# A change to a kernel

A Trainium2 kernel in raw Bass. Each change is traced through the code before it is run; then its result is given, and at the end why.

## The inputs

From the reference program:

~~~python
kernel_name = 'mk_vit_tower_d1_tok_img256_r4_9e0397'
~~~

The reference program's inputs, by name, type and shape:

~~~text
x: float32 [64, 128, 64, 3]
L0_tok_ln0_g: float32 [192]
L0_tok_ln0_b: float32 [192]
L0_tok_ln1_g: float32 [128]
L0_tok_ln1_b: float32 [128]
L0_tok_conv1_w: float32 [128, 128, 5, 3]
L0_tok_conv1_b: float32 [128]
L0_tok_conv2_w: float32 [128, 128, 5, 2]
L0_tok_conv2_b: float32 [128]
L0_tok_conv3_w: float32 [256, 128, 5, 2]
L0_tok_conv3_b: float32 [256]
L0_tok_out_w: float32 [128, 64]
L0_tok_out_b: float32 [64]
L0_attn_wqv_w: float32 [1536, 64]
L0_attn_wqv_b: float32 [1536]
L0_attn_wk: float32 [8, 64]
L0_attn_fanin_w: float32 [64, 64]
L0_attn_fanin_b: float32 [64]
L0_ffn_router_w: float32 [32, 64]
L0_ffn_router_b: float32 [32]
L0_ffn_W1: float32 [32, 64, 16]
L0_ffn_b1: float32 [32, 16]
L0_ffn_W2: float32 [32, 16, 64]
L0_ffn_b2: float32 [32, 64]
~~~

## The kernel

This version passes the check below. Parts that the changes do not touch are left out, as marked.

~~~python
from contextlib import ExitStack
import concourse.bass as bass
from concourse import mybir
F32 = mybir.dt.float32
BF16 = mybir.dt.bfloat16
ALU = mybir.AluOpType
ACT = mybir.ActivationFunctionType
AX = mybir.AxisListType
T = 128
J = 64
LAT = 64
HEADS = 8
HW = HEADS * LAT
E, HID = 32, 16
EPS = 1e-5
SB = 16
CHUNKS = T // SB
RING = 4
SLOTS = 2 * CHUNKS * HEADS
NOT_CHOSEN = -1e30
SHARED = [(2, 5), (1, 5), (2, 5), (1, 5), (2, 5), (1, 5), (2, 5), (0, 2, 4, 6)]
assert len(SHARED) == CHUNKS
A_BATCH = sum(len(x) for x in SHARED)
A_PAIR = 2 * A_BATCH
D_PAIR = SLOTS - A_PAIR
PLACES = 3
LEVELS = 6
def shared(slot):
    c, h = slot // HEADS % CHUNKS, slot % HEADS
    return h in SHARED[c]
D_BEFORE = [sum(not shared(x) for x in range(s)) for s in range(SLOTS + 1)]
A_BEFORE = [sum(shared(x) for x in range(s)) for s in range(SLOTS + 1)]
class Steps:
    def __init__(self, names):
        self.names = names.split()
    def after(self, n, name):
        return n * len(self.names) + (self.names.index(name) + 1)
TOK_PE = Steps("conv1 conv2 conv3 turn out")
TOK_ACT = Steps("relu1 relu2 relu3a relu3b turned")
LN = "stat{0}0 stat{0}1 wait{0} aggr{0}0 aggr{0}1 eps{0} "
LN_APPLY = "gain{0}0 gain{0}1 shift{0}0 shift{0}1 "
TOK_DVE = Steps("".join(LN.format(x) + LN_APPLY.format(x) for x in "abc") + LN.format("d") + "norm0 norm1 h")
TOK_POOL = Steps("rstda rstdb rstdc rstdd")
NORM_DVE = Steps("stat0 stat1 wait aggr0 aggr1 eps x0 x1")
NORM_POOL = Steps("rstd hx")
NORM_PE = Steps("turn")
NORM_ACT = Steps("turned0 turned")
HAND_ACT = Steps("xT hx")
K_POOL = Steps("k rest1 part3")
K_ACT = Steps("part1 part2 kTa kTb")
K_PE = Steps("kTa kTb")
Q_PE = Steps("q")
Q_ACT = Steps("qpart1 qpart2")
Q_DVE = Steps("qrest1")
Q_POOL = Steps("qpart3")
AT_PE = Steps("vf vb turna turnb pv")
AT_ACT = Steps("vf vb exp0 exp1 exp2 exp3 exp4 exp5 exp6 exp7 scale0 scale1 scale2 scale3 scale4 scale5 scale6 scale7 turneda turnedb tanh")
AT_DVE = Steps("den rden gate")
EX_PE = Steps("fan turn route turnoh hida hidb out back")
EX_DVE = Steps("h2 stat0 stat1 wait aggr0 aggr1 eps x0 x1 max eq rev max2 noh result")
EX_POOL = Steps("rstd")
EX_ACT = Steps("turned0 turned noh oh relua relub relu0 relu")
KQ_AT = dict(k=0, part1=11, rest1=12, part2=24, part3=25, kTa=44, kTb=46, q=12, qpart1=13, qrest1=14, qpart2=15, qpart3=16)
AT_AT = dict(vf=2, vb=4, exp=8, den=17, scale=18, turna=22, turnb=25, pv=28, tanh=36)
SECOND = 66
EX_AT = dict(fan=39, h2=40, rstd=41, x=50, turn=52, route=55, pick=56, turnoh=58, hida=61, hidb=63, out=66, back=72)
NORM_AT = dict(stat=20, rstd=21, x=32, turn=42, hx=45)
HAND_AT = dict(xT=34, hx=44)
TOK_AT = dict(a=2, conv1=14, b=31, conv2=42, c=54, conv3=65, d=87, turn=99, out=102, root=1, gap=9)
def vit_tower(nc, a, out):
    PAIRS = a["x"].shape[0] // 2
    x_v = a["x"].rearrange("b t f -> t b f")
    out_v = out.rearrange("b t w -> t b w")
    with ExitStack() as ctx:
        def sb(name, shape, dt=F32):
            return ctx.enter_context(nc.sbuf_tensor(name, shape, dt))
        def sem(name):
            return ctx.enter_context(nc.semaphore(name))
        ident = sb("ident", [T, T])
# ... lines 80 to 102 left out
        half = sb("half", [T, 2])
# ... lines 104 to 118 left out
        rstd = {k: sb("rstd" + k, [T, 2]) for k in "abcdne"}
# ... lines 120 to 125 left out
        k = sb("k", [T, HEADS, 2, 32])
        kparts = sb("kparts", [T, HEADS, 2, 3, 32], BF16)
        kT = sb("kT", [T, 2, HEADS, 2, T], BF16)
        qrest = sb("qrest", [T, HW])
        qparts = sb("qparts", [T, 2, 3, HW], BF16)
        flat = sb("flat", [T, RING, SB, HW], BF16)
        absd = sb("absd", [T, 2, 2, 2, SB, 32])
        S = sb("S", [T, 2, HEADS, T])
        P = sb("P", [T, HEADS, T])
        PT = sb("PT", [T, HEADS, T])
        den = sb("den", [T, HEADS])
        den1 = sb("den1", [T, HEADS])
        rden = sb("rden", [T, HEADS])
        v = sb("v", [T, 2, HW])
        th = sb("th", [T, T])
        gT = sb("gT", [T, 2, T])
        h2 = sb("h2", [T, 2, LAT])
        x2 = sb("x2", [T, 2, LAT])
        xa = sb("xa", [T, 2 * T])
        top = sb("top", [T, 2])
# ... lines 146 to 153 left out
        psU = ctx.enter_context(nc.psum_tensor("psU", [T, PLACES, 2, SB, 32], F32))
        psC = ctx.enter_context(nc.psum_tensor("psC", [T, 512], F32))
        psZ = ctx.enter_context(nc.psum_tensor("psZ", [T, 512], F32))
# ... lines 157 to 159 left out
        zeroed = sem("zeroed")
        x_in = sem("x_in")
        stored = sem("stored")
        flat_in = [sem(f"flat_in{n}") for n in range(RING)]
        d_made = sem("d_made")
        d_done = sem("d_done")
        a_made = sem("a_made")
        a_abs = sem("a_abs")
        a_tree = sem("a_tree")
        tok_pe, tok_act, tok_dve, tok_pool = (sem("tok_" + e) for e in ("pe", "act", "dve", "pool"))
        norm_pe, norm_act, norm_dve, norm_pool = (sem("norm_" + e) for e in ("pe", "act", "dve", "pool"))
        hand_act = sem("hand_act")
        keys_pe, keys_act, keys_pool = (sem("keys_" + e) for e in ("pe", "act", "pool"))
        queries_pe, queries_act, queries_dve, queries_pool = (sem("queries_" + e) for e in ("pe", "act", "dve", "pool"))
        at_pe, at_act, at_dve = (sem("at_" + e) for e in ("pe", "act", "dve"))
# ... lines 175 to 185 left out
        READY = 18
        LOADED = 16 * (len(weights) + len(parts_of))
# ... lines 188 to 204 left out
            def load_x(p):
                sp.wait_ge(tok_dve, TOK_DVE.after(p - 1, "gaina1"))
                sp.dma_start(xin[:, :, :], x_v[:, bass.ds(2 * p, 2), :]).then_inc(x_in, 16)
# ... lines 208 to 234 left out
        def _(pe):
            bank = [None]
            def take_bank(reader, value):
                if bank[0] is not None:
                    pe.wait_ge(*bank[0])
                bank[0] = (reader, value)
            def unit(i, slot):
                b, c, hd = slot // 64, slot // HEADS % CHUNKS, slot % HEADS
                if slot % 64 == 0:
                    pe.wait_ge(keys_act, K_ACT.after(2 * i + b, "kTb"))
                if hd == 0:
                    pe.wait_ge(flat_in[c % RING], 48 * (4 * i + (slot // HEADS) // RING + 1))
                if slot % 64 == 64 - RING * HEADS and not (isinstance(i, int) and 2 * i + b + 1 == 2 * PAIRS):
                    pe.wait_ge(queries_pool, Q_POOL.after(2 * i + b + 1, "qpart3"))
                if slot >= PLACES:
                    before, j = slot - PLACES, i
                else:
                    before, j = max(s for s in range(SLOTS) if s % PLACES == slot), i - 1
                if isinstance(j, int) and j < 0:
                    pass
                elif shared(before):
                    pe.wait_ge(a_abs, A_PAIR * j + A_BEFORE[before + 1])
                else:
                    pe.wait_ge(d_done, D_PAIR * j + D_BEFORE[before + 1])
                dst, made = psU[:, slot % PLACES], a_made if shared(slot) else d_made
                for hf in range(2):
                    lo = hd * LAT + hf * 32
                    mm = nc.tensor.matmul(dst[:, hf], kT[0:99, b, hd, hf, :],
                                          flat[0:99, c % RING, :, lo:lo + 32], start=True, stop=True)
                mm.then_inc(made, 1)
            def tok(p, slot):
                n = slot - TOK_AT["conv1"]
                if 0 <= n < 15:
                    dy, m = n // 3, n % 3
                    dx, o, w0, wn = ((1, 0, 0, 3), (0, 1, 0, 2), (2, 0, 1, 2))[m]
                    if n == 0:
                        pe.wait_ge(tok_dve, TOK_DVE.after(p, "shifta1"))
                        if not (isinstance(p, int) and p == 0):
                            pe.wait_ge(tok_dve, TOK_DVE.after(p - 1, "h"))
                    o_v = psC[:, 0:6 * J].rearrange("p (b j w) -> p b j w", b=2, w=3)
                    mm = nc.tensor.matmul(o_v[:, :, :, o:o + wn], w1[:, 3 * dy + dx, :],
                                          c1in[:, :, dy:dy + J, w0:w0 + wn], start=(n == 0), stop=(n == 14))
                    if n == 14:
                        mm.then_inc(tok_pe, 1)
                n = slot - TOK_AT["conv2"]
                if 0 <= n < 10:
                    if n == 0:
                        pe.wait_ge(tok_act, TOK_ACT.after(p, "relu1"))
                        pe.wait_ge(tok_dve, TOK_DVE.after(p, "shiftb1"))
                    dy, dx = n // 2, n % 2
                    mm = nc.tensor.matmul(psC[:, 0:4 * J].rearrange("p (b j w) -> p b j w", b=2, w=2),
                                          w2[:, n, :], c2in[:, :, dy:dy + J, dx:dx + 2],
                                          start=(n == 0), stop=(n == 9))
                    if n == 9:
                        mm.then_inc(tok_pe, 1)
                n = slot - TOK_AT["conv3"]
                if 0 <= n < 20:
                    if n == 0:
                        pe.wait_ge(tok_act, TOK_ACT.after(p, "relu2"))
                        pe.wait_ge(tok_dve, TOK_DVE.after(p, "shiftc1"))
                    hf, m = n // 10, n % 10
                    dy, dx = m // 2, m % 2
                    mm = nc.tensor.matmul(psC[:, hf * T:hf * T + T].rearrange("p (b j) -> p b j", b=2),
                                          w3[:, m, hf * T:hf * T + T], c3in[:, :, dy:dy + J, dx],
                                          start=(m == 0), stop=(m == 9))
                    if n == 19:
                        mm.then_inc(tok_pe, 1)
                if slot == TOK_AT["turn"]:
                    pe.wait_ge(tok_act, TOK_ACT.after(p, "relu3b"))
                    pe.wait_ge(tok_dve, TOK_DVE.after(p, "norm1"))
                    for b in range(2):
                        mm = nc.tensor.transpose(psC[:, b * T:b * T + T], resn[:, b, :], ident[:, :])
                    mm.then_inc(tok_pe, 1)
                if slot == TOK_AT["out"]:
                    pe.wait_ge(tok_act, TOK_ACT.after(p, "turned"))
                    for b in range(2):
                        mm = nc.tensor.matmul(psC[:, b * LAT:b * LAT + LAT], resT[:, b, :], wout[:, :],
                                              start=True, stop=True)
                    mm.then_inc(tok_pe, 1)
# ... lines 314 to 319 left out
            def kq(p, b, slot):
                g = 2 * p + b
                for n, name in enumerate(("kTa", "kTb")):
                    if slot == KQ_AT[name]:
                        take_bank(keys_act, K_ACT.after(g, name))
                        pe.wait_ge(keys_pool, K_POOL.after(g, "part3"))
                        for m in range(8):
                            mm = nc.tensor.transpose(
                                psZb[0:96, m * T:m * T + T],
                                kparts[:, 4 * n + m // 2, m % 2, :, :].rearrange("p a w -> p (a w)"), ident_b[:, :])
                        mm.then_inc(keys_pe, 1)
                if slot == KQ_AT["q"]:
                    take_bank(queries_dve, Q_DVE.after(g, "qrest1"))
                    pe.wait_ge(norm_act, NORM_ACT.after(p, "turned"))
                    nc.tensor.matmul(psZ[:, :], x1T[0:65, b * T:b * T + T], wqv[0:65, 0:HW],
                                     start=True, stop=True).then_inc(queries_pe, 1)
            def attend(p, b, slot):
                g = 2 * p + b
                for n, name in enumerate(("vf", "vb")):
                    if slot == AT_AT[name]:
                        take_bank(at_act, AT_ACT.after(g, name))
                        pe.wait_ge(hand_act, HAND_ACT.after(p, "xT"))
                        nc.tensor.matmul(psZ[:, :], x1T_late[0:65, b * T:b * T + T],
                                         wqv[0:65, (1 + n) * HW:(2 + n) * HW],
                                         start=True, stop=True).then_inc(at_pe, 1)
                for n, name in enumerate(("turna", "turnb")):
                    if slot == AT_AT[name]:
                        take_bank(at_act, AT_ACT.after(g, ("turneda", "turnedb")[n]))
                        pe.wait_ge(at_act, AT_ACT.after(g, ("scale3", "scale7")[n]))
                        for m in range(4):
                            mm = nc.tensor.transpose(psZ[:, m * T:m * T + T], P[:, 4 * n + m, :], ident[:, :])
                        mm.then_inc(at_pe, 1)
                n = slot - AT_AT["pv"]
                if 0 <= n < HEADS:
                    if n == 0:
                        take_bank(at_dve, AT_DVE.after(g, "gate"))
                        pe.wait_ge(at_act, AT_ACT.after(g, "turnedb"))
                    nc.tensor.matmul(psZ[0:LAT, 0:T], v[:, 1, n * LAT:n * LAT + LAT], P[:, n, :],
                                     start=(n == 0), stop=False)
                    mm = nc.tensor.matmul(psZ[0:LAT, 0:T], v[:, 0, n * LAT:n * LAT + LAT], PT[:, n, :],
                                          start=False, stop=(n == HEADS - 1))
                    if n == HEADS - 1:
                        mm.then_inc(at_pe, 1)
            def experts(p, slot):
                if slot == EX_AT["fan"]:
                    take_bank(ex_dve, EX_DVE.after(p, "h2"))
                    pe.wait_ge(at_dve, AT_DVE.after(2 * p + 1, "gate"))
                    for b in range(2):
                        mm = nc.tensor.matmul(psZ[:, b * LAT:b * LAT + LAT], gT[0:65, b, :], wfan[0:65, :],
                                              start=True, stop=True)
                    mm.then_inc(ex_pe, 1)
                if slot == EX_AT["turn"]:
                    take_bank(ex_act, EX_ACT.after(p, "turned"))
                    pe.wait_ge(ex_dve, EX_DVE.after(p, "x1"))
                    nc.tensor.transpose(psZ[:, 0:T], x2[:, :, :].rearrange("p b w -> p (b w)"),
                                        ident[:, :]).then_inc(ex_pe, 1)
                if slot == EX_AT["route"]:
                    take_bank(ex_dve, EX_DVE.after(p, "eq"))
                    for b in range(2):
                        mm = nc.tensor.matmul(psZ[:, b * E:b * E + E], xa[0:65, b * T:b * T + T], wroute[0:65, :],
                                              start=True, stop=True)
                    mm.then_inc(ex_pe, 1)
                if slot == EX_AT["turnoh"]:
                    take_bank(ex_act, EX_ACT.after(p, "oh"))
                    pe.wait_ge(ex_dve, EX_DVE.after(p, "noh"))
                    for b in range(2):
                        mm = nc.tensor.transpose(psZ[0:E, b * T:b * T + T], noh[:, b, :], ident[:, :])
                    mm.then_inc(ex_pe, 1)
                for n, name in enumerate(("hida", "hidb")):
                    if slot == EX_AT[name]:
                        take_bank(ex_act, EX_ACT.after(p, ("relua", "relub")[n]))
                        for m in range(2):
                            q = 2 * n + m
                            mm = nc.tensor.matmul(psZ[:, m * 256:m * 256 + 256], we1[:, q * T:q * T + T], xa[:, :],
                                                  start=True, stop=True)
                        mm.then_inc(ex_pe, 1)
                if slot == EX_AT["out"]:
                    take_bank(ex_act, EX_ACT.after(p, "relu"))
                    for q in range(4):
                        nc.tensor.matmul(psZ[0:LAT, 0:256], we2[:, q, :], hT[:, q, :], start=(q == 0), stop=False)
                    nc.tensor.matmul(psZ[0:LAT, 0:256], be2[:, :], ohT[:, :], start=False,
                                     stop=True).then_inc(ex_pe, 1)
                if slot == EX_AT["back"]:
                    take_bank(ex_dve, EX_DVE.after(p, "result"))
                    nc.tensor.transpose(psZ[:, 0:2 * LAT], fT[:, :], ident[:, :]).then_inc(ex_pe, 1)
            def prologue():
                pe.wait_ge(loaded, LOADED)
# ... lines 407 to 414 left out
                    tok(1, s)
            def iteration(i, late=True, tokens=True, ahead=True):
                if not isinstance(i, int) or i > 0:
                    if KQ_AT["kTb"] > AT_AT["pv"]:
                        bank[0] = (keys_act, K_ACT.after(2 * i, "kTb"))
                    else:
                        bank[0] = (at_dve, AT_DVE.after(2 * i - 2, "gate"))
                for s in range(SLOTS):
                    unit(i, s)
                    if late:
                        attend(i - 1, 1, s)
                    kq(i, 1, s)
                    if late:
# ... lines 428 to 435 left out
            def epilogue():
                for s in range(SLOTS):
                    attend(PAIRS - 1, 1, s)
                    experts(PAIRS - 1, s)
            program(pe, prologue, iteration, epilogue)
        @block.scalar
        def _(act):
            def unit(i, slot):
                if not shared(slot):
                    return
                n = A_BEFORE[slot]
                act.wait_ge(a_made, A_PAIR * i + n + 1)
                if n % 2 == 0 and not (isinstance(i, int) and i == 0 and n < 4):
                    act.wait_ge(a_tree, LEVELS * (A_BATCH * i + n // 2 - 1))
                nc.scalar.activation(absd[:, n // 2 % 2, n % 2], psU[:, slot % PLACES], ACT.Abs).then_inc(a_abs, 1)
            def tok(p, slot):
                if slot == TOK_AT["conv1"] + 15:
                    act.wait_ge(tok_pe, TOK_PE.after(p, "conv1"))
                    nc.scalar.activation(y1[:, :, :], psC[:, 0:6 * J].rearrange("p (b f) -> p b f", b=2), ACT.Relu,
                                         bias=b1[:, 0:1]).then_inc(tok_act, 1)
                if slot == TOK_AT["conv2"] + 10:
                    act.wait_ge(tok_pe, TOK_PE.after(p, "conv2"))
                    nc.scalar.activation(y2[:, :, :], psC[:, 0:4 * J].rearrange("p (b f) -> p b f", b=2), ACT.Relu,
                                         bias=b2[:, 0:1]).then_inc(tok_act, 1)
                if slot == TOK_AT["conv3"] + 20:
                    act.wait_ge(tok_pe, TOK_PE.after(p, "conv3"))
                    for hf in range(2):
                        nc.scalar.activation(res[:, :, hf * J:hf * J + J],
                                             psC[:, hf * T:hf * T + T].rearrange("p (b j) -> p b j", b=2), ACT.Relu,
                                             bias=b3[:, hf:hf + 1]).then_inc(tok_act, 1)
                if slot == TOK_AT["turn"] + 1:
                    act.wait_ge(tok_pe, TOK_PE.after(p, "turn"))
                    nc.scalar.activation(resT[:, :, :], psC[:, 0:2 * T].rearrange("p (b t) -> p b t", b=2),
                                         ACT.Identity, bias=ln1b_col[:, 0:1], scale=ln1g_col[:, 0:1])\
                        .then_inc(tok_act, 1)
            def norm(p, slot):
                if slot == NORM_AT["turn"] + 1:
                    act.wait_ge(norm_pe, NORM_PE.after(p, "turn"))
                    if not (isinstance(p, int) and p == 0):
                        act.wait_ge(hand_act, HAND_ACT.after(p - 1, "xT"))
                    for b in range(2):
                        nc.scalar.activation(x1T[0:LAT, b * T:b * T + T], psZ[b * LAT:b * LAT + LAT, 0:T],
                                             ACT.Copy).then_inc(norm_act, 1)
            def hand(p, slot):
                if slot == HAND_AT["xT"]:
# ... lines 481 to 489 left out
            def kq(p, b, slot):
# ... lines 491 to 497 left out
                for n, name in enumerate(("kTa", "kTb")):
                    if slot == KQ_AT[name] + 1:
                        act.wait_ge(keys_pe, K_PE.after(g, name))
                        if not (isinstance(p, int) and p == 0):
                            act.wait_ge(d_made, D_PAIR * (p - 1) + D_BEFORE[64 * (b + 1)])
                        nc.scalar.activation(kT[0:96, b, 4 * n:4 * n + 4, :, :].rearrange("p h a t -> p (h a t)"),
                                             psZb[0:96, 0:8 * T], ACT.Copy).then_inc(keys_act, 1)
                if slot == KQ_AT["qpart1"]:
                    act.wait_ge(queries_pe, Q_PE.after(g, "q"))
                    if not (isinstance(p, int) and p == 0):
                        act.wait_ge(flat_in[RING - 1], 48 * (4 * (p - 1) + 2 * b + 2))
                        act.wait_ge(flat_in[RING - 2], 48 * (4 * (p - 1) + 2 * b + 2))
                        act.wait_ge(flat_in[RING - 3], 48 * (4 * (p - 1) + 2 * b + 2))
                        act.wait_ge(flat_in[RING - 4], 48 * (4 * (p - 1) + 2 * b + 2))
                    nc.scalar.activation(qparts[:, b, 0, :], psZ[:, :], ACT.Copy).then_inc(queries_act, 1)
                if slot == KQ_AT["qpart2"]:
                    act.wait_ge(queries_dve, Q_DVE.after(g, "qrest1"))
                    nc.scalar.activation(qparts[:, b, 1, :], qrest[:, :], ACT.Copy).then_inc(queries_act, 1)
            def attend(p, b, slot):
                g = 2 * p + b
                for n, name in enumerate(("vf", "vb")):
                    if slot == AT_AT[name] + 1:
                        act.wait_ge(at_pe, AT_PE.after(g, name))
                        nc.scalar.activation(v[:, n, :], psZ[:, :], ACT.Copy).then_inc(at_act, 1)
                n = slot - AT_AT["exp"]
                if 0 <= n < HEADS:
                    if n == 0:
                        act.wait_ge(d_done, D_PAIR * p + D_BEFORE[64 * (b + 1)])
                        act.wait_ge(a_tree, LEVELS * (A_BATCH * p + A_BATCH // 2 * (b + 1)))
                    nc.scalar.activation(P[:, n, :], S[:, b, n, :], ACT.Exp, scale=-1.0 / 8.0,
                                         accum_out=den[:, n:n + 1]).then_inc(at_act, 1)
                n = slot - AT_AT["scale"]
                if 0 <= n < HEADS:
                    if n == 0:
                        act.wait_ge(at_dve, AT_DVE.after(g, "rden"))
                    nc.scalar.activation(P[:, n, :], P[:, n, :], ACT.Copy, scale=rden[:, n:n + 1]).then_inc(at_act, 1)
                for n, name in enumerate(("turna", "turnb")):
                    if slot == AT_AT[name] + 1:
                        act.wait_ge(at_pe, AT_PE.after(g, name))
                        nc.scalar.activation(PT[:, 4 * n:4 * n + 4, :].rearrange("p h t -> p (h t)"), psZ[:, :],
                                             ACT.Copy).then_inc(at_act, 1)
                if slot == AT_AT["tanh"]:
                    act.wait_ge(at_pe, AT_PE.after(g, "pv"))
                    if not (isinstance(g, int) and g == 0):
                        act.wait_ge(at_dve, AT_DVE.after(g - 1, "gate"))
                    nc.scalar.activation(th[0:LAT, :], psZ[0:LAT, 0:T], ACT.Tanh, scale=0.851).then_inc(at_act, 1)
            def experts(p, slot):
                if slot == EX_AT["turn"] + 1:
                    act.wait_ge(ex_pe, EX_PE.after(p, "turn"))
                    for b in range(2):
                        nc.scalar.activation(xa[0:LAT, b * T:b * T + T], psZ[b * LAT:b * LAT + LAT, 0:T],
                                             ACT.Copy).then_inc(ex_act, 1)
                if slot == EX_AT["turnoh"] + 1:
                    act.wait_ge(ex_pe, EX_PE.after(p, "turnoh"))
                    nc.scalar.activation(xa[96:128, :], psZ[0:E, 0:2 * T], ACT.Copy).then_inc(ex_act, 1)
                    nc.scalar.activation(ohT[0:E, :], psZ[0:E, 0:2 * T], ACT.Identity, bias=one[0:E, 0:1],
                                         scale=-1.0).then_inc(ex_act, 1)
                for n, name in enumerate(("hida", "hidb")):
                    if slot == EX_AT[name] + 1:
                        act.wait_ge(ex_pe, EX_PE.after(p, name))
                        nc.scalar.activation(hT[:, 2 * n:2 * n + 2, :].rearrange("p a t -> p (a t)"), psZ[:, :],
                                             ACT.Relu).then_inc(ex_act, 1)
                if slot == EX_AT["out"] + 1:
                    act.wait_ge(ex_pe, EX_PE.after(p, "out"))
                    for b in range(2):
                        nc.scalar.activation(fT[b * LAT:b * LAT + LAT, :], psZ[0:LAT, b * T:b * T + T],
                                             ACT.Relu).then_inc(ex_act, 1)
# ... lines 565 to 597 left out
        def _(dve):
            def unit(i, slot):
                if shared(slot):
                    return
                b, c, hd = slot // 64, slot // HEADS % CHUNKS, slot % HEADS
                n = D_BEFORE[slot]
                if slot % 64 == 0 and not (isinstance(i, int) and i == 0):
                    dve.wait_ge(at_act, AT_ACT.after(2 * i + b - 2, "exp7"))
                dve.wait_ge(d_made, D_PAIR * i + n + 1)
                nc.vector.tensor_reduce(S[:, b, hd, SB * c:SB * c + SB],
                                        psU[:, slot % PLACES].rearrange("p a s w -> p s a w"), AX.XY, ALU.add,
                                        apply_absolute_value=True).then_inc(d_done, 1)
            def stats(x, name, sm, after):
                for b in range(2):
                    nc.vector.bn_stats(st[name][:, b, :], x[:, b, :]).then_inc(sm, 1)
                dve.wait_ge(sm, after("stat1"))
                nc.vector.memset(spare[:, :], 0.0).then_inc(sm, 1)
                for b in range(2):
                    nc.vector.bn_aggr(mv[name][:, b, :], st[name][:, b, :]).then_inc(sm, 1)
                dve.wait_ge(sm, after("aggr1"))
                nc.vector.tensor_scalar_add(ve[name][:, :], mv[name][:, :, 1], EPS).then_inc(sm, 1)
            def affine(x, name, g, bb, dst, n, p):
                for b in range(2):
                    nc.vector.scalar_tensor_tensor(lt[:, b, 0:n], x[:, b, :], mv[name][:, b, 0:1], g[:, :],
                                                   ALU.subtract, ALU.mult).then_inc(tok_dve, 1)
                dve.wait_ge(tok_pool, TOK_POOL.after(p, "rstd" + name))
                for b in range(2):
                    dve.wait_ge(tok_dve, TOK_DVE.after(p, f"gain{name}{b}"))
                    nc.vector.scalar_tensor_tensor(dst[:, b, 2:2 + J, :].rearrange("p j w -> p (j w)"),
                                                   lt[:, b, 0:n], rstd[name][:, b:b + 1], bb[:, :],
                                                   ALU.mult, ALU.add).then_inc(tok_dve, 1)
            def tok(p, slot):
                def after(name):
                    return lambda s: TOK_DVE.after(p, s[:-1] + name + s[-1])
                if slot == TOK_AT["a"]:
                    dve.wait_ge(x_in, 16 * (p + 1))
                    if not (isinstance(p, int) and p == 0):
                        dve.wait_ge(tok_dve, TOK_DVE.after(p - 1, "h"))
                    stats(xin, "a", tok_dve, after("a"))
                if slot == TOK_AT["a"] + TOK_AT["gap"]:
                    affine(xin, "a", ln0g, ln0b, c1in, 3 * J, p)
                if slot == TOK_AT["b"]:
                    dve.wait_ge(tok_act, TOK_ACT.after(p, "relu1"))
                    stats(y1, "b", tok_dve, after("b"))
                if slot == TOK_AT["b"] + TOK_AT["gap"]:
                    affine(y1, "b", ln0g, ln0b, c2in, 3 * J, p)
                if slot == TOK_AT["c"]:
                    dve.wait_ge(tok_act, TOK_ACT.after(p, "relu2"))
                    stats(y2, "c", tok_dve, after("c"))
                if slot == TOK_AT["c"] + TOK_AT["gap"]:
                    affine(y2, "c", ln1g, ln1b, c3in, 2 * J, p)
                if slot == TOK_AT["d"]:
                    dve.wait_ge(tok_act, TOK_ACT.after(p, "relu3b"))
                    stats(res, "d", tok_dve, after("d"))
                if slot == TOK_AT["d"] + TOK_AT["gap"]:
                    dve.wait_ge(tok_pool, TOK_POOL.after(p, "rstdd"))
                    for b in range(2):
                        nc.vector.tensor_scalar(resn[:, b, :], res[:, b, :], mv["d"][:, b, 0:1], rstd["d"][:, b:b + 1],
                                                ALU.subtract, ALU.mult).then_inc(tok_dve, 1)
                if slot == TOK_AT["out"] + 1:
                    dve.wait_ge(tok_pe, TOK_PE.after(p, "out"))
                    if not (isinstance(p, int) and p == 0):
                        dve.wait_ge(norm_pool, NORM_POOL.after(p - 1, "hx"))
                    nc.vector.tensor_tensor(h[:, :, :], psC[:, 0:2 * LAT].rearrange("p (b w) -> p b w", b=2),
                                            bout[:, :, :], ALU.add).then_inc(tok_dve, 1)
# ... lines 663 to 681 left out
            def attend(p, b, slot):
                g = 2 * p + b
                if slot == AT_AT["den"]:
                    dve.wait_ge(at_act, AT_ACT.after(g, "exp7"))
                    nc.vector.tensor_scalar_add(den1[:, :], den[:, :], 1.0).then_inc(at_dve, 1)
                    dve.wait_ge(at_dve, AT_DVE.after(g, "den"))
                    nc.vector.reciprocal(rden[:, :], den1[:, :]).then_inc(at_dve, 1)
                if slot == AT_AT["tanh"] + 1:
                    dve.wait_ge(at_act, AT_ACT.after(g, "tanh"))
                    nc.vector.scalar_tensor_tensor(gT[0:LAT, b, :], th[0:LAT, :], 1.0, psZ[0:LAT, 0:T],
                                                   ALU.add, ALU.mult).then_inc(at_dve, 1)
            def experts(p, slot):
                def done(name):
                    return EX_DVE.after(p, name)
                zr = psZ[:, 0:2 * E].rearrange("p (b e) -> p b e", b=2)
                zl = psZ[:, 0:2 * LAT].rearrange("p (b w) -> p b w", b=2)
                if slot == EX_AT["h2"]:
                    dve.wait_ge(ex_pe, EX_PE.after(p, "fan"))
                    dve.wait_ge(hand_act, HAND_ACT.after(p, "hx"))
                    nc.vector.scalar_tensor_tensor(h2[:, :, :], zl, 0.5, hx_late[:, :, :],
                                                   ALU.mult, ALU.add).then_inc(ex_dve, 1)
                    dve.wait_ge(ex_dve, done("h2"))
                    stats(h2, "e", ex_dve, done)
                if slot == EX_AT["x"]:
                    dve.wait_ge(ex_pool, EX_POOL.after(p, "rstd"))
                    for b in range(2):
                        nc.vector.tensor_scalar(x2[:, b, :], h2[:, b, :], mv["e"][:, b, 0:1], rstd["e"][:, b:b + 1],
                                                ALU.subtract, ALU.mult).then_inc(ex_dve, 1)
                if slot == EX_AT["pick"]:
                    dve.wait_ge(ex_pe, EX_PE.after(p, "route"))
                    nc.vector.tensor_reduce(top[:, :], zr, AX.X, ALU.max).then_inc(ex_dve, 1)
                    dve.wait_ge(ex_dve, done("max"))
                    nc.vector.tensor_tensor(eq[:, :, :], zr, top[:, :].unsqueeze(2).broadcast_to([T, 2, E]),
                                            ALU.is_ge).then_inc(ex_dve, 1)
                    dve.wait_ge(ex_dve, done("eq"))
                    nc.vector.tensor_tensor(rev[:, :, :], eq[:, :, :], rank[:, :, :], ALU.mult).then_inc(ex_dve, 1)
                    dve.wait_ge(ex_dve, done("rev"))
                    nc.vector.tensor_reduce(top2[:, :], rev[:, :, :], AX.X, ALU.max).then_inc(ex_dve, 1)
                    dve.wait_ge(ex_dve, done("max2"))
                    nc.vector.tensor_tensor(noh[:, :, :], rev[:, :, :], top2[:, :].unsqueeze(2).broadcast_to([T, 2, E]),
                                            ALU.is_lt).then_inc(ex_dve, 1)
                if slot == EX_AT["back"] + 1:
                    dve.wait_ge(ex_pe, EX_PE.after(p, "back"))
                    if not (isinstance(p, int) and p == 0):
                        dve.wait_ge(stored, 16 * p)
                    nc.vector.tensor_tensor(result[:, :, :], zl, h2[:, :, :], ALU.add).then_inc(ex_dve, 1)
# ... lines 728 to 779 left out
        def _(pool):
            def unit(i, slot):
                if not shared(slot) or A_BEFORE[slot] % 2 == 0:
                    return
                b, c, hd = slot // 64, slot // HEADS % CHUNKS, slot % HEADS
                n = A_BEFORE[slot]
                heads = SHARED[c]
                first = heads[heads.index(hd) - 1]
                buf = n // 2 % 2
                base = LEVELS * (A_BATCH * i + n // 2)
                pool.wait_ge(a_abs, A_PAIR * i + n + 1)
                t = absd[:, buf]
                lo, hi = (t[:, :, m].rearrange("p u s w -> p u (s w)") for m in range(2))
                nc.gpsimd.tensor_tensor(lo, lo, hi, ALU.add).then_inc(a_tree, 1)
                w = 32
                for level in range(1, LEVELS):
                    w //= 2
                    lo, hi = t[:, :, 0, :, 0:w], t[:, :, 0, :, w:2 * w]
                    dst = lo
                    if level == LEVELS - 1:
                        dst = S[:, b, first:hd + 1:hd - first, SB * c:SB * c + SB].unsqueeze(3)
                        if slot % 64 < 8 and not (isinstance(i, int) and i == 0):
                            pool.wait_ge(at_act, AT_ACT.after(2 * i + b - 2, "exp7"))
                    pool.wait_ge(a_tree, base + level)
                    nc.gpsimd.tensor_tensor(dst, lo, hi, ALU.add).then_inc(a_tree, 1)
            def root(name, dve_sem, value, pool_sem):
                pool.wait_ge(dve_sem, value)
                nc.gpsimd.tensor_tensor(rstd[name][:, :], ve[name][:, :], half[:, :], ALU.pow).then_inc(pool_sem, 1)
            def tok(p, slot):
                for name in "abcd":
                    if slot == TOK_AT[name] + TOK_AT["root"]:
                        root(name, tok_dve, TOK_DVE.after(p, "eps" + name), tok_pool)
# ... lines 812 to 840 left out
            def experts(p, slot):
                if slot == EX_AT["rstd"]:
                    root("e", ex_dve, EX_DVE.after(p, "eps"), ex_pool)
# ... lines 844 to 875 left out
    def rows(v, *shape):
        return np.broadcast_to(np.reshape(v, (1,) + shape), (T,) + shape)
    def taps(w):
        w = np.transpose(w, (1, 2, 3, 0))
        return w.reshape(w.shape[0], -1, w.shape[3])
    def with_bias(w, b):
        return np.concatenate([w, np.reshape(b, (1, -1))], axis=0)
# ... lines 883 to 906 left out
def kernel(**inputs):
# ... lines 908 to 912 left out
    aps = {name: nc.dram_tensor("in_" + name, v.shape, mb.dt.from_np(v.dtype), kind="ExternalInput").ap()
           for name, v in arrays.items()}
    out = nc.dram_tensor("out_h", (arrays["x"].shape[0], T, LAT), F32, kind="ExternalOutput").ap()
# ... lines 916 to 919 left out
~~~

## The check

Each version is built for the chip and then run in the instruction-level simulator with its race detector on. The run must end, and the outputs must be finite and agree with the reference within bounds. A version can fail by a data race, a semaphore race, a deadlock, NaN or inf, wrong values, a read of memory that it has not written, or a refusal by the build. The simulator fills memory that was never written with NaN and refuses most reads of bytes that still belong to an earlier tile.

## Change 1, to the kernel above

~~~diff
--- before.py
+++ after.py
@@ -18,18 +18,25 @@
 RING = 4
 SLOTS = 2 * CHUNKS * HEADS
 NOT_CHOSEN = -1e30
-SHARED = [(2, 5), (1, 5), (2, 5), (1, 5), (2, 5), (1, 5), (2, 5), (0, 2, 4, 6)]
-assert len(SHARED) == CHUNKS
-A_BATCH = sum(len(x) for x in SHARED)
-A_PAIR = 2 * A_BATCH
+SHARED = 2 * [(2, 5), (1, 5), (2, 5), (1, 5), (2, 5), (1, 5), (2, 5), (0, 2, 4, 6)]
+assert len(SHARED) == 2 * CHUNKS and all(len(x) % 2 == 0 and HEADS - 1 not in x for x in SHARED)
+A_PAIR = sum(len(x) for x in SHARED)
+TREES = A_PAIR // 2
 D_PAIR = SLOTS - A_PAIR
+SPLIT = 2 * CHUNKS * [(0, 4, 7)]
+PART = SB // 2
 PLACES = 3
+GROUPS = 3
+assert TREES % GROUPS == 0
 LEVELS = 6
 def shared(slot):
-    c, h = slot // HEADS % CHUNKS, slot % HEADS
-    return h in SHARED[c]
+    return slot % HEADS in SHARED[slot // HEADS]
+def split(slot):
+    return slot % HEADS in SPLIT[slot // HEADS] and not shared(slot)
 D_BEFORE = [sum(not shared(x) for x in range(s)) for s in range(SLOTS + 1)]
 A_BEFORE = [sum(shared(x) for x in range(s)) for s in range(SLOTS + 1)]
+C_BEFORE = [PART * sum(split(x) for x in range(s)) for s in range(SLOTS + 1)]
+C_PAIR = C_BEFORE[SLOTS]
 class Steps:
     def __init__(self, names):
         self.names = names.split()
@@ -54,19 +61,21 @@
 Q_DVE = Steps("qrest1")
 Q_POOL = Steps("qpart3")
 AT_PE = Steps("vf vb turna turnb pv")
-AT_ACT = Steps("vf vb exp0 exp1 exp2 exp3 exp4 exp5 exp6 exp7 scale0 scale1 scale2 scale3 scale4 scale5 scale6 scale7 turneda turnedb tanh")
-AT_DVE = Steps("den rden gate")
+AT_ACT = Steps("vf vb exp0 exp1 exp2 exp3 exp4 exp5 exp6 exp7 scale0 scale1 scale2 scale3 scale4 scale5 scale6 scale7 turneda turnedb half tanh")
+AT_DVE = Steps("den rden sum gate")
 EX_PE = Steps("fan turn route turnoh hida hidb out back")
 EX_DVE = Steps("h2 stat0 stat1 wait aggr0 aggr1 eps x0 x1 max eq rev max2 noh result")
 EX_POOL = Steps("rstd")
 EX_ACT = Steps("turned0 turned noh oh relua relub relu0 relu")
+def spread(slot, at, length, count):
+    return [n for n in range(count) if at + n * length // count == slot]
 KQ_AT = dict(k=0, part1=11, rest1=12, part2=24, part3=25, kTa=44, kTb=46, q=12, qpart1=13, qrest1=14, qpart2=15, qpart3=16)
-AT_AT = dict(vf=2, vb=4, exp=8, den=17, scale=18, turna=22, turnb=25, pv=28, tanh=36)
+AT_AT = dict(vf=2, vb=4, exp=8, exp_len=8, den=17, scale=18, scale_len=8, turna=22, turnb=25, pv=28, pv_len=8, half=36, sum=37, tanh=39, gate=41)
 SECOND = 66
-EX_AT = dict(fan=39, h2=40, rstd=41, x=50, turn=52, route=55, pick=56, turnoh=58, hida=61, hidb=63, out=66, back=72)
+EX_AT = dict(fan=43, h2=44, rstd=45, x=50, turn=52, route=55, pick=56, turnoh=58, hida=61, hidb=63, out=66, back=72)
 NORM_AT = dict(stat=20, rstd=21, x=32, turn=42, hx=45)
 HAND_AT = dict(xT=34, hx=44)
-TOK_AT = dict(a=2, conv1=14, b=31, conv2=42, c=54, conv3=65, d=87, turn=99, out=102, root=1, gap=9)
+TOK_AT = dict(a=2, conv1=14, len1=15, b=31, conv2=42, len2=10, c=54, conv3=65, len3=20, d=87, turn=99, out=102, root=1, gap=9)
 def vit_tower(nc, a, out):
     PAIRS = a["x"].shape[0] // 2
     x_v = a["x"].rearrange("b t f -> t b f")
@@ -129,14 +138,16 @@
         qrest = sb("qrest", [T, HW])
         qparts = sb("qparts", [T, 2, 3, HW], BF16)
         flat = sb("flat", [T, RING, SB, HW], BF16)
-        absd = sb("absd", [T, 2, 2, 2, SB, 32])
+        absd = sb("absd", [T, GROUPS, 2, 2, SB, 32])
+        unread = sb("unread", [T, PART, 2, 32], BF16)
         S = sb("S", [T, 2, HEADS, T])
-        P = sb("P", [T, HEADS, T])
-        PT = sb("PT", [T, HEADS, T])
+        P = sb("P", [T, HEADS, 2, T])
         den = sb("den", [T, HEADS])
         den1 = sb("den1", [T, HEADS])
         rden = sb("rden", [T, HEADS])
-        v = sb("v", [T, 2, HW])
+        v = sb("v", [T, HEADS, 2, LAT])
+        o_half = sb("o_half", [T, T])
+        o = sb("o", [T, T])
         th = sb("th", [T, T])
         gT = sb("gT", [T, 2, T])
         h2 = sb("h2", [T, 2, LAT])
@@ -163,6 +174,7 @@
         flat_in = [sem(f"flat_in{n}") for n in range(RING)]
         d_made = sem("d_made")
         d_done = sem("d_done")
+        c_done = sem("c_done")
         a_made = sem("a_made")
         a_abs = sem("a_abs")
         a_tree = sem("a_tree")
@@ -256,15 +268,22 @@
                     pe.wait_ge(a_abs, A_PAIR * j + A_BEFORE[before + 1])
                 else:
                     pe.wait_ge(d_done, D_PAIR * j + D_BEFORE[before + 1])
+                    if split(before):
+                        pe.wait_ge(c_done, C_PAIR * j + C_BEFORE[before + 1])
                 dst, made = psU[:, slot % PLACES], a_made if shared(slot) else d_made
                 for hf in range(2):
                     lo = hd * LAT + hf * 32
+                    if split(slot):
+                        for m in range(2):
+                            mm = nc.tensor.matmul(
+                                dst[:, m].rearrange("p (s a) w -> p s a w", a=2)[:, :, hf, :], kT[0:99, b, hd, hf, :],
+                                flat[0:99, c % RING, m * PART:m * PART + PART, lo:lo + 32], start=True, stop=True)
+                        continue
                     mm = nc.tensor.matmul(dst[:, hf], kT[0:99, b, hd, hf, :],
                                           flat[0:99, c % RING, :, lo:lo + 32], start=True, stop=True)
                 mm.then_inc(made, 1)
             def tok(p, slot):
-                n = slot - TOK_AT["conv1"]
-                if 0 <= n < 15:
+                for n in spread(slot, TOK_AT["conv1"], TOK_AT["len1"], 15):
                     dy, m = n // 3, n % 3
                     dx, o, w0, wn = ((1, 0, 0, 3), (0, 1, 0, 2), (2, 0, 1, 2))[m]
                     if n == 0:
@@ -276,8 +295,7 @@
                                           c1in[:, :, dy:dy + J, w0:w0 + wn], start=(n == 0), stop=(n == 14))
                     if n == 14:
                         mm.then_inc(tok_pe, 1)
-                n = slot - TOK_AT["conv2"]
-                if 0 <= n < 10:
+                for n in spread(slot, TOK_AT["conv2"], TOK_AT["len2"], 10):
                     if n == 0:
                         pe.wait_ge(tok_act, TOK_ACT.after(p, "relu1"))
                         pe.wait_ge(tok_dve, TOK_DVE.after(p, "shiftb1"))
@@ -287,8 +305,7 @@
                                           start=(n == 0), stop=(n == 9))
                     if n == 9:
                         mm.then_inc(tok_pe, 1)
-                n = slot - TOK_AT["conv3"]
-                if 0 <= n < 20:
+                for n in spread(slot, TOK_AT["conv3"], TOK_AT["len3"], 20):
                     if n == 0:
                         pe.wait_ge(tok_act, TOK_ACT.after(p, "relu2"))
                         pe.wait_ge(tok_dve, TOK_DVE.after(p, "shiftc1"))
@@ -347,17 +364,15 @@
                         take_bank(at_act, AT_ACT.after(g, ("turneda", "turnedb")[n]))
                         pe.wait_ge(at_act, AT_ACT.after(g, ("scale3", "scale7")[n]))
                         for m in range(4):
-                            mm = nc.tensor.transpose(psZ[:, m * T:m * T + T], P[:, 4 * n + m, :], ident[:, :])
+                            mm = nc.tensor.transpose(psZ[:, m * T:m * T + T], P[:, 4 * n + m, 0, :], ident[:, :])
                         mm.then_inc(at_pe, 1)
-                n = slot - AT_AT["pv"]
-                if 0 <= n < HEADS:
+                for n in spread(slot, AT_AT["pv"], AT_AT["pv_len"], HEADS):
                     if n == 0:
-                        take_bank(at_dve, AT_DVE.after(g, "gate"))
+                        take_bank(at_dve, AT_DVE.after(g, "sum"))
                         pe.wait_ge(at_act, AT_ACT.after(g, "turnedb"))
-                    nc.tensor.matmul(psZ[0:LAT, 0:T], v[:, 1, n * LAT:n * LAT + LAT], P[:, n, :],
-                                     start=(n == 0), stop=False)
-                    mm = nc.tensor.matmul(psZ[0:LAT, 0:T], v[:, 0, n * LAT:n * LAT + LAT], PT[:, n, :],
-                                          start=False, stop=(n == HEADS - 1))
+                    mm = nc.tensor.matmul(psZ[:, 0:2 * T], v[:, n, :, :].rearrange("p a w -> p (a w)"),
+                                          P[:, n, :, :].rearrange("p a t -> p (a t)"),
+                                          start=(n == 0), stop=(n == HEADS - 1))
                     if n == HEADS - 1:
                         mm.then_inc(at_pe, 1)
             def experts(p, slot):
@@ -418,7 +433,7 @@
                     if KQ_AT["kTb"] > AT_AT["pv"]:
                         bank[0] = (keys_act, K_ACT.after(2 * i, "kTb"))
                     else:
-                        bank[0] = (at_dve, AT_DVE.after(2 * i - 2, "gate"))
+                        bank[0] = (at_dve, AT_DVE.after(2 * i - 2, "sum"))
                 for s in range(SLOTS):
                     unit(i, s)
                     if late:
@@ -441,23 +456,32 @@
         @block.scalar
         def _(act):
             def unit(i, slot):
+                if split(slot):
+                    b, c, hd = slot // 64, slot // HEADS % CHUNKS, slot % HEADS
+                    act.wait_ge(d_made, D_PAIR * i + D_BEFORE[slot + 1])
+                    if C_BEFORE[slot] > 0 or not isinstance(i, int) or i > 0:
+                        act.wait_ge(c_done, C_PAIR * i + C_BEFORE[slot])
+                    for s in range(PART):
+                        q = SB * c + s
+                        nc.scalar.activation(unread[:, s, :, :], psU[:, slot % PLACES, 0, 2 * s:2 * s + 2, :], ACT.Abs,
+                                             accum_out=S[:, b, hd, q:q + 1]).then_inc(c_done, 1)
                 if not shared(slot):
                     return
                 n = A_BEFORE[slot]
                 act.wait_ge(a_made, A_PAIR * i + n + 1)
-                if n % 2 == 0 and not (isinstance(i, int) and i == 0 and n < 4):
-                    act.wait_ge(a_tree, LEVELS * (A_BATCH * i + n // 2 - 1))
-                nc.scalar.activation(absd[:, n // 2 % 2, n % 2], psU[:, slot % PLACES], ACT.Abs).then_inc(a_abs, 1)
+                if n % 2 == 0 and not (isinstance(i, int) and i == 0 and n < 2 * GROUPS):
+                    act.wait_ge(a_tree, LEVELS * (TREES * i + n // 2 - (GROUPS - 1)))
+                nc.scalar.activation(absd[:, n // 2 % GROUPS, n % 2], psU[:, slot % PLACES], ACT.Abs).then_inc(a_abs, 1)
             def tok(p, slot):
-                if slot == TOK_AT["conv1"] + 15:
+                if slot == TOK_AT["conv1"] + TOK_AT["len1"]:
                     act.wait_ge(tok_pe, TOK_PE.after(p, "conv1"))
                     nc.scalar.activation(y1[:, :, :], psC[:, 0:6 * J].rearrange("p (b f) -> p b f", b=2), ACT.Relu,
                                          bias=b1[:, 0:1]).then_inc(tok_act, 1)
-                if slot == TOK_AT["conv2"] + 10:
+                if slot == TOK_AT["conv2"] + TOK_AT["len2"]:
                     act.wait_ge(tok_pe, TOK_PE.after(p, "conv2"))
                     nc.scalar.activation(y2[:, :, :], psC[:, 0:4 * J].rearrange("p (b f) -> p b f", b=2), ACT.Relu,
                                          bias=b2[:, 0:1]).then_inc(tok_act, 1)
-                if slot == TOK_AT["conv3"] + 20:
+                if slot == TOK_AT["conv3"] + TOK_AT["len3"]:
                     act.wait_ge(tok_pe, TOK_PE.after(p, "conv3"))
                     for hf in range(2):
                         nc.scalar.activation(res[:, :, hf * J:hf * J + J],
@@ -518,29 +542,32 @@
                 for n, name in enumerate(("vf", "vb")):
                     if slot == AT_AT[name] + 1:
                         act.wait_ge(at_pe, AT_PE.after(g, name))
-                        nc.scalar.activation(v[:, n, :], psZ[:, :], ACT.Copy).then_inc(at_act, 1)
-                n = slot - AT_AT["exp"]
-                if 0 <= n < HEADS:
+                        nc.scalar.activation(v[:, :, 1 - n, :], psZ[:, :].rearrange("p (h w) -> p h w", h=HEADS),
+                                             ACT.Copy).then_inc(at_act, 1)
+                for n in spread(slot, AT_AT["exp"], AT_AT["exp_len"], HEADS):
                     if n == 0:
                         act.wait_ge(d_done, D_PAIR * p + D_BEFORE[64 * (b + 1)])
-                        act.wait_ge(a_tree, LEVELS * (A_BATCH * p + A_BATCH // 2 * (b + 1)))
-                    nc.scalar.activation(P[:, n, :], S[:, b, n, :], ACT.Exp, scale=-1.0 / 8.0,
+                        act.wait_ge(a_tree, LEVELS * (TREES * p + A_BEFORE[64 * (b + 1)] // 2))
+                        act.wait_ge(c_done, C_PAIR * p + C_BEFORE[64 * (b + 1)])
+                    nc.scalar.activation(P[:, n, 0, :], S[:, b, n, :], ACT.Exp, scale=-1.0 / 8.0,
                                          accum_out=den[:, n:n + 1]).then_inc(at_act, 1)
-                n = slot - AT_AT["scale"]
-                if 0 <= n < HEADS:
+                for n in spread(slot, AT_AT["scale"], AT_AT["scale_len"], HEADS):
                     if n == 0:
                         act.wait_ge(at_dve, AT_DVE.after(g, "rden"))
-                    nc.scalar.activation(P[:, n, :], P[:, n, :], ACT.Copy, scale=rden[:, n:n + 1]).then_inc(at_act, 1)
+                    nc.scalar.activation(P[:, n, 0, :], P[:, n, 0, :], ACT.Copy, scale=rden[:, n:n + 1]).then_inc(at_act, 1)
                 for n, name in enumerate(("turna", "turnb")):
                     if slot == AT_AT[name] + 1:
                         act.wait_ge(at_pe, AT_PE.after(g, name))
-                        nc.scalar.activation(PT[:, 4 * n:4 * n + 4, :].rearrange("p h t -> p (h t)"), psZ[:, :],
-                                             ACT.Copy).then_inc(at_act, 1)
-                if slot == AT_AT["tanh"]:
+                        nc.scalar.activation(P[:, 4 * n:4 * n + 4, 1, :],
+                                             psZ[:, :].rearrange("p (h t) -> p h t", h=4), ACT.Copy).then_inc(at_act, 1)
+                if slot == AT_AT["half"]:
                     act.wait_ge(at_pe, AT_PE.after(g, "pv"))
                     if not (isinstance(g, int) and g == 0):
-                        act.wait_ge(at_dve, AT_DVE.after(g - 1, "gate"))
-                    nc.scalar.activation(th[0:LAT, :], psZ[0:LAT, 0:T], ACT.Tanh, scale=0.851).then_inc(at_act, 1)
+                        act.wait_ge(at_dve, AT_DVE.after(g - 1, "sum"))
+                    nc.scalar.activation(o_half[0:LAT, :], psZ[LAT:2 * LAT, T:2 * T], ACT.Copy).then_inc(at_act, 1)
+                if slot == AT_AT["tanh"]:
+                    act.wait_ge(at_dve, AT_DVE.after(g, "sum"))
+                    nc.scalar.activation(th[0:LAT, :], o[0:LAT, :], ACT.Tanh, scale=0.851).then_inc(at_act, 1)
             def experts(p, slot):
                 if slot == EX_AT["turn"] + 1:
                     act.wait_ge(ex_pe, EX_PE.after(p, "turn"))
@@ -604,9 +631,13 @@
                 if slot % 64 == 0 and not (isinstance(i, int) and i == 0):
                     dve.wait_ge(at_act, AT_ACT.after(2 * i + b - 2, "exp7"))
                 dve.wait_ge(d_made, D_PAIR * i + n + 1)
-                nc.vector.tensor_reduce(S[:, b, hd, SB * c:SB * c + SB],
-                                        psU[:, slot % PLACES].rearrange("p a s w -> p s a w"), AX.XY, ALU.add,
-                                        apply_absolute_value=True).then_inc(d_done, 1)
+                if split(slot):
+                    dst = S[:, b, hd, SB * c + PART:SB * c + SB]
+                    src, axes = psU[:, slot % PLACES, 1].rearrange("p (s a) w -> p s (a w)", a=2), AX.X
+                else:
+                    dst = S[:, b, hd, SB * c:SB * c + SB]
+                    src, axes = psU[:, slot % PLACES].rearrange("p a s w -> p s a w"), AX.XY
+                nc.vector.tensor_reduce(dst, src, axes, ALU.add, apply_absolute_value=True).then_inc(d_done, 1)
             def stats(x, name, sm, after):
                 for b in range(2):
                     nc.vector.bn_stats(st[name][:, b, :], x[:, b, :]).then_inc(sm, 1)
@@ -686,9 +717,15 @@
                     nc.vector.tensor_scalar_add(den1[:, :], den[:, :], 1.0).then_inc(at_dve, 1)
                     dve.wait_ge(at_dve, AT_DVE.after(g, "den"))
                     nc.vector.reciprocal(rden[:, :], den1[:, :]).then_inc(at_dve, 1)
-                if slot == AT_AT["tanh"] + 1:
+                if slot == AT_AT["sum"]:
+                    dve.wait_ge(at_act, AT_ACT.after(g, "half"))
+                    if not (isinstance(g, int) and g == 0):
+                        dve.wait_ge(at_dve, AT_DVE.after(g - 1, "gate"))
+                    nc.vector.tensor_tensor(o[0:LAT, :], psZ[0:LAT, 0:T], o_half[0:LAT, :], ALU.add)\
+                        .then_inc(at_dve, 1)
+                if slot == AT_AT["gate"]:
                     dve.wait_ge(at_act, AT_ACT.after(g, "tanh"))
-                    nc.vector.scalar_tensor_tensor(gT[0:LAT, b, :], th[0:LAT, :], 1.0, psZ[0:LAT, 0:T],
+                    nc.vector.scalar_tensor_tensor(gT[0:LAT, b, :], th[0:LAT, :], 1.0, o[0:LAT, :],
                                                    ALU.add, ALU.mult).then_inc(at_dve, 1)
             def experts(p, slot):
                 def done(name):
@@ -783,10 +820,10 @@
                     return
                 b, c, hd = slot // 64, slot // HEADS % CHUNKS, slot % HEADS
                 n = A_BEFORE[slot]
-                heads = SHARED[c]
+                heads = SHARED[slot // HEADS]
                 first = heads[heads.index(hd) - 1]
-                buf = n // 2 % 2
-                base = LEVELS * (A_BATCH * i + n // 2)
+                buf = n // 2 % GROUPS
+                base = LEVELS * (TREES * i + n // 2)
                 pool.wait_ge(a_abs, A_PAIR * i + n + 1)
                 t = absd[:, buf]
                 lo, hi = (t[:, :, m].rearrange("p u s w -> p u (s w)") for m in range(2))
~~~

### Trace

1. Hunks in order.
- Constants: `SHARED` has 16 rows, `A_PAIR`=36, `TREES`=18 (the old `A_BATCH`), `D_PAIR`=92, `PART`=8, `GROUPS`=3; new `split`, `C_BEFORE`.
- Steps: `half` added to `AT_ACT`, `sum` to `AT_DVE`; slots half=36, sum=37, tanh=39, gate=41, fan=43, h2=44, rstd=45.
- Buffers: `absd` has 3 groups, new `unread`, `o_half`, `o`; `PT` merges into `P`; `v` reshaped; semaphore `c_done`.
- PE `unit`: `c_done` wait, four matmuls into `psU` per split slot.
- PE `tok`: `spread`. PE `attend`: one `pv` matmul per head into `psZ[:, 0:256]`, bank released at `sum`.
- ACT `unit`: Abs with `accum_out` into `S`, `absd` rotation. ACT `attend`: new layouts, `half`, `tanh` from `o`.
- DVE `unit`: half reduce. DVE `attend`: `sum`, `gate`. Pool `unit`: indices.

2. Counts. Split heads are 0, 4, 7 in chunks 0 to 6; in chunk 7 heads 0 and 4 are shared, leaving 7. That is 22 per image, so `C_BEFORE[64]`=176 and `C_PAIR`=352. ACT gives 8 increments per split slot, 44·8=352. `spread` with length equal to count returns n = slot − at, so the `tok`, exp, scale and pv slots are unchanged.

3. SBUF growth per partition: `absd` +8192 B, `unread` 8·2·32·2=1024 B, `o_half` and `o` 1024 B; `P` and `v` keep their totals. About 10 KiB is added. Several allocations are left out, so no total can be formed.

4. Split matmuls. A place of `psU` is 2·16·32·4=4096 B, two banks; `dst[:, m]` is one bank. The view `p (s a) w -> p s a w` at `hf` gives [128, 8, 32], 256 columns, matching `flat[.., 8 rows, 32]`. Does `start=True` for hf=1 destroy hf=0's data in that bank? The Trainium skill, "PSUM — Partial Sum Buffer", states that a first matmul clears the written bits of the bank but not the data. Nothing accumulates, so both halves stay readable. The last `mm` (hf=1, m=1) carries `d_made`; matmuls complete in program order.

5. Do ACT and DVE collide in a split place? ACT reads `psU[:, place, 0, 2s:2s+2, :]`, bank m=0, rows (s, a), query `SB*c+s`. DVE reads index 1, the other bank, and writes `S[.., SB*c+8:SB*c+16]`. The banks differ and the `S` columns are disjoint. Both wait for `d_made`: slot 0, i=0, ACT needs `D_BEFORE[1]`=1 and DVE n+1=1.

6. Reuse of a place. Slot 3 follows slot 0 (split) and waits `d_done`≥1 and `c_done`≥8. Slot 7 follows slot 4: `c_done`≥16. At the wrap, slots 0, 1, 2 follow 126, 127, 125; slot 127 is head 7, split, so slot 1 waits `c_done`≥352·(i−1)+352. `c_done` has one incrementing engine, so each value names one instruction.

7. `unread` is rewritten at each split slot. `act.wait_ge(c_done, C_PAIR*i + C_BEFORE[slot])` waits for all earlier writes: 8 at slot 4, 352 at slot 0 of i=1. Within a slot the rows s differ. Nothing reads it.

8. ACT's new writes to `S[:, b]` against the earlier Exp reads of image g−2, on the same engine. ACT `unit` has no explicit wait on `exp7`. For b=1, slot 64: `attend(i-1, 1)` ran exp at slots 8 to 15. `scale0` at slot 18 waits `rden`, which follows DVE's wait on `exp7`, so ACT has seen `exp7` complete before slot 64. For b=0, slot 0: `SECOND`=66 puts the exps of image 2i−2 at 74 to 81 of the previous iteration and its `scale0` at 84, the same chain; the call itself is left out. The read side waits `c_done`≥352p+176(b+1), 176 for g=0.

9. Does `accum_out` overwrite `S`? The Trainium skill, "ScalarE: Activation LUTs", says only that an ACTIVATE can give an accumulator output; the companion table page says it sums fp32 results along the free dimension. `den` is never cleared in the printed lines and is rewritten for every image by the same operand, which requires overwrite. The sum covers 2·32 elements, the full 64 of a head. The fp32 sum is unaffected if taken before bf16 rounding; rounding first would cost about 0.4% per term. Whether a 3-D operand or a bf16 output with fp32 `accum_out` is refused, the Trainium skill does not say; this stays open.

10. `absd` rotation. For n=6, i=0: buffer 0, wait `a_tree`≥6·(3−2)=6, the end of tree 0. For n=0, i=1: wait 6·16=96, trees 0 to 15 done, and tree 15 used buffer 0. 18%3=0 keeps the index aligned, and Pool uses the same `buf`. The exp wait is 6·(18p+9(b+1)), equal to the old value.

11. `pv` values. `v[:, n, 0]` is vb (1−n with n=1), `v[:, n, 1]` is vf. The output rows 0:64 × columns 0:128 hold vb·P, rows 64:128 × columns 128:256 hold vf·PT. Their sum equals the old accumulation. `half` copies the second block to partitions 0:64, the same shift form as the `xa` copy, and `sum` adds it to the first. `tensor_tensor` has one PSUM input; `gate` has two SBUF inputs both at partition 0.

12. `psZ` ordering. `half` waits `pv`; `sum` waits `half`, so ACT and DVE never share the bank. `fan` at 43 takes the bank after `sum`. `tanh` and `gate` now read SBUF only. Increment order matches the names: half before tanh, sum before gate. Slots 37 to 41 lie before `fan` 43 and `kTa` 44; NORM `turn` at 42 is left out, as is the order of calls in `iteration`.

13. New buffers. `o_half`: rewritten after `sum` of g−1. `o`: `sum` waits `gate` of g−1, which followed `tanh`. `th`: the removed wait on `gate` of g−1 is replaced by `tanh` waiting `sum` g, which waited `gate` g−1. `gT`: `gate` writes `gT[:, b]` after `fan` of the previous pair? `sum` follows `pv`, a later matmul than that `fan`, so yes. `v` and `P` rewrites follow `vf` of g+1, which completes after `pv` g. All first reads of `o_half`, `o`, `th`, `v` and `P` have a printed writer.

14. Deadlock? PE at slot s waits for ACT's unit s−3; ACT's waits up to that point name PE work of earlier slots. `tanh` at 39 needs DVE slot 37, which needs `d_made` up to 37 and ACT slot 36. DVE `gate` at 41 needs ACT 39, PE `fan` at 43 needs DVE 41, `h2` 44 needs PE 43, `x` 50 needs Pool 45. Every wait points to the same or an earlier slot, with no cycle. For b=0 `gate` falls at 107, inside 128.

15. No fault follows from the printed lines. The open items are SBUF space and the `accum_out` operand form (both a build refusal), then the indirect ordering of step 8. The riskiest new access is ACT's read of `psU` bank 0 against PE's reuse of the place, closed by `pe.wait_ge(c_done, C_PAIR * j + C_BEFORE[before + 1])`. The forecast is a pass.

Verdict before the run: it passes the check (chance of passing: 70 in 100).

### Result

The version passed the check.

## Why change 1 passed

A near version failed with a data race:

~~~text
PsumBankConflict: PSUM bank conflict (core 0): Activation READ(psU) and the earlier DVE READ(psU) both use PSUM bank 0, partitions 0-31, and nothing orders them: the earlier instruction is DVE instruction #107 and engine Activation is only synchronized with DVE instructions through #105.
Prior Instruction I-6152 : DVE TensorReduce wait:S[d_made]>=1 out=[dt.float32@S_set+6:[[2048, 128], [1, 10]]] in=[dt.float32@psU_set+192:[[3072, 128], [32, 10], [512, 2], [1, 32]]] op=AluOpType.add axis=AxisListType.XY apply_absolute_value=True  update:S[d_done]++1
[cut]
~~~

From that version to this one (the hunks that bear on the fault; one other is left out):

~~~diff
--- before.py
+++ after.py
@@ -25,5 +25,5 @@
 D_PAIR = SLOTS - A_PAIR
 SPLIT = 2 * CHUNKS * [(0, 4, 7)]
-PART = 6
+PART = SB // 2
 PLACES = 3
 GROUPS = 3
@@ -274,4 +274,10 @@
                 for hf in range(2):
                     lo = hd * LAT + hf * 32
+                    if split(slot):
+                        for m in range(2):
+                            mm = nc.tensor.matmul(
+                                dst[:, m].rearrange("p (s a) w -> p s a w", a=2)[:, :, hf, :], kT[0:99, b, hd, hf, :],
+                                flat[0:99, c % RING, m * PART:m * PART + PART, lo:lo + 32], start=True, stop=True)
+                        continue
                     mm = nc.tensor.matmul(dst[:, hf], kT[0:99, b, hd, hf, :],
                                           flat[0:99, c % RING, :, lo:lo + 32], start=True, stop=True)
@@ -454,7 +460,9 @@
                     b, c, hd = slot // 64, slot // HEADS % CHUNKS, slot % HEADS
                     act.wait_ge(d_made, D_PAIR * i + D_BEFORE[slot + 1])
+                    if C_BEFORE[slot] > 0 or not isinstance(i, int) or i > 0:
+                        act.wait_ge(c_done, C_PAIR * i + C_BEFORE[slot])
                     for s in range(PART):
                         q = SB * c + s
-                        nc.scalar.activation(unread[:, :, :], psU[:, slot % PLACES, :, s, :], ACT.Abs,
+                        nc.scalar.activation(unread[:, s, :, :], psU[:, slot % PLACES, 0, 2 * s:2 * s + 2, :], ACT.Abs,
                                              accum_out=S[:, b, hd, q:q + 1]).then_inc(c_done, 1)
                 if not shared(slot):
@@ -624,8 +632,11 @@
                     dve.wait_ge(at_act, AT_ACT.after(2 * i + b - 2, "exp7"))
                 dve.wait_ge(d_made, D_PAIR * i + n + 1)
-                lo = PART if split(slot) else 0
-                nc.vector.tensor_reduce(S[:, b, hd, SB * c + lo:SB * c + SB],
-                                        psU[:, slot % PLACES, :, lo:, :].rearrange("p a s w -> p s a w"), AX.XY, ALU.add,
-                                        apply_absolute_value=True).then_inc(d_done, 1)
+                if split(slot):
+                    dst = S[:, b, hd, SB * c + PART:SB * c + SB]
+                    src, axes = psU[:, slot % PLACES, 1].rearrange("p (s a) w -> p s (a w)", a=2), AX.X
+                else:
+                    dst = S[:, b, hd, SB * c:SB * c + SB]
+                    src, axes = psU[:, slot % PLACES].rearrange("p a s w -> p s a w"), AX.XY
+                nc.vector.tensor_reduce(dst, src, axes, ALU.add, apply_absolute_value=True).then_inc(d_done, 1)
             def stats(x, name, sm, after):
                 for b in range(2):
~~~

The exposed place is a split slot, where ACT and DVE read one place of `psU` at once, each waiting on the producer through `d_made` and neither on the other. The rule comes from the Trainium skill, "PSUM — Partial Sum Buffer": two engines on one bank and quadrant collide, reads against reads included, even at disjoint columns. The message agrees.

A place is two banks. In the near version the bank index was `hf`, so both readers spanned both banks: ACT `psU[:, slot % PLACES, :, s, :]`, DVE `psU[:, slot % PLACES, :, lo:, :]`. I-6152 is that DVE read at slot 0: `d_made`>=1, offset 192 = 6·32, 10 rows, `[512, 2]` crossing both banks. The ACT reader is likely the split Abs of slot 0.

The passing version puts queries 0 to 7 in `dst[:, m]` with m=0 and 8 to 15 with m=1. ACT reads index 0, DVE index 1, so no bank is shared. In the earlier kernel each slot had one reader, chosen by `shared(slot)`. Both `start=True` matmuls share a bank safely, since that flag clears bits, not data.

The near version also wrote all of `unread` again for each query without a `c_done` wait; the passing version uses row `s` and that wait. Behaviour on the chip: not run.

The trace in hindsight. Step 5 decided it, with step 4's layout: ACT reads bank m=0, DVE bank m=1. Step 15 named PE's reuse of the place as the riskiest access; the near run stopped instead on the ACT and DVE read pair that step 5 closed. The pass settles the SBUF space of step 3 and the `accum_out` form and overwrite of step 9, for the build and simulator. Step 8 for b=0, and steps 12 and 14 for call order, rested on left-out lines.

To carry over. When one matmul result in PSUM is divided between ScalarE and VectorE readers that wait only on the producer, check that each reader's access pattern stays in its own bank or quadrant. Disjoint columns of one bank still collide, even when both engines only read.
